# Gated linear attention followed by Sinkhorn-routed top-two expert feed-forward, with residuals

A Trainium2 kernel in raw Bass, and a series of changes to it. Each change is traced through the code, then its result is given.

The kernel normalises the input, runs causal linear attention in groups of four 128-token tiles, and routes every token to a pair of experts. Tokens are scattered by expert pair into `sorted_rows`, so that each tile of 128 rows uses one pair, whose numbers stand in `pair_row`. In the expert phase sync loads rows into four slots, the tensor engine runs `turn_row`, `up`, `turn` and `down`, scalar runs the Relu and `save_hT`, vector runs `save_xT`, `product` and `save_y`, and gpsimd scatters `y`. With `k = 2 * i + e`, each step of the tensor engine's loop issues `up` for `k + 2`, `turn` for `k + 1` and `down` for `k`; `xT`, `relu`, `h` and `hT` have two slots each. Counting semaphores order the engines, and those awaited through `wait` start at `AHEAD`.

## The inputs

The reference program's inputs, by name, type and shape:

~~~text
L0_attn_x: float32 [8, 1024, 128]
L0_attn_qkv_w: float32 [128, 384]
L0_attn_qkv_b: float32 [384]
L0_attn_gate_w: float32 [128, 128]
L0_attn_gate_b: float32 [128]
L0_attn_ln_g: float32 [128]
L0_attn_ln_b: float32 [128]
L0_ffn_router_w: float32 [8, 128]
L0_ffn_router_b: float32 [8]
L0_ffn_temperature: float32 [1]
L0_ffn_wg: float32 [8, 128, 256]
L0_ffn_wp: float32 [8, 128, 256]
L0_ffn_wo: float32 [8, 256, 128]
~~~

## The kernel

This version passes the check below. Parts that the changes do not touch are left out, as marked.

~~~python
from contextlib import ExitStack
import concourse.bass as bass
from concourse import mybir
F32 = mybir.dt.float32
BF16 = mybir.dt.bfloat16
I32 = mybir.dt.int32
U32 = mybir.dt.uint32
ALU = mybir.AluOpType
ACT = mybir.ActivationFunctionType
AX_X = mybir.AxisListType.X
LN_EPS = 1e-5
DEN_EPS = 1e-6
GATE_EPS = 1e-8
SINKHORN_ITERS = 3
TEMP_MIN = 0.1
BIG = 4.0
AHEAD = 4
def sparse_block_kernel(nc, x, qkv_w, qkv_b, gate_w, gate_b, ln_g, ln_b,
                        router_w, router_b, temperature, wg, wp, wo, out):
    P = nc.NUM_PARTITIONS
    B, T, D = x.shape
    E, _, FF = wg.shape
    C = T // P
    NT = B * C
    G = 4
    GW = G * P
    NG = NT // G
    GB = C // G
    D1 = D + 1
    FB = FF // P
    NTOK = NT * P
    K = E * (E - 1) // 2
    TILES = 4
    NS = -(-(NT + K - 1) // TILES) * TILES
    ROW = D + 3
    KB = 7
# ... lines 37 to 39 left out
    sorted_rows = nc.dram_tensor("sorted_rows", (NS * P, ROW), F32).ap()
    expert_out = nc.dram_tensor("expert_out", (NTOK + NS * P, D), F32).ap()
    with ExitStack() as ctx:
        def sb(name, shape, dt=F32):
            return ctx.enter_context(nc.sbuf_tensor(name, shape, dt))
        def sem(name):
            return ctx.enter_context(nc.semaphore(name))
# ... lines 47 to 75 left out
        rtemp = sb("rtemp", [P, 1])
        w_gp = sb("w_gp", [P, E, 2 * FF])
        w_o = sb("w_o", [P, E, FB, D])
        stats = sb("stats", [P, NT, 6])
        m_sum = sb("m_sum", [P, NT])
# ... lines 81 to 102 left out
        w_high = sb("w_high", [P, NT])
        expert_no = sb("expert_no", [P, E])
        class_no = sb("class_no", [P, K])
        pair_of = sb("pair_of", [P, 2, K])
        part_no = sb("part_no", [P, 1])
        empty_row = sb("empty_row", [P, NS])
        ones_h = sb("ones_h", [P, P], BF16)
        before_h = sb("before_h", [P, P], BF16)
        wide = sb("wide", [P, 2 * K * NT])
        slot_w = wide[:, 0:K * NT].rearrange("p (k t) -> p k t", t=NT)
        member = wide[:, K * NT:3 * K * NT // 2].bitcast(BF16).rearrange("p (k t) -> p k t", t=NT)
        tile_before = wide[0:NT, 3 * K * NT // 2:2 * K * NT].bitcast(BF16).rearrange("p (k t) -> p k t", t=NT)
        tile_sum = sb("tile_sum", [NT, K], BF16)
        class_sum = sb("class_sum", [K, 1], I32)
        class_tiles = sb("class_tiles", [K, 1], I32)
        class_tilesf = sb("class_tilesf", [K, 1])
        bounds_r = sb("bounds_r", [K, 2, K])
        bounds = sb("bounds", [P, 2, K])
        bounds_w = sb("bounds_w", [P, K])
        slot = sb("slot", [P, NT])
        slot_u = sb("slot_u", [P, NT], U32)
        in_class = sb("in_class", [P, 2, K])
        is_class = sb("is_class", [P, K])
        pairs_w = sb("pairs_w", [P, 2, K])
        pairs = sb("pairs", [P, 2])
        pair_row = sb("pair_row", [1, P, 2], I32)
        zeros = sb("zeros", [P, ROW])
        xr = sb("xr", [P, G, D])
        th, sg, kg, ek, rk, eq, rq = (wide[:, a * GW:(a + 1) * GW] for a in range(7))
        kp = sb("kp", [P, 2, G, P])
        qp = sb("qp", [P, 2, G, P])
        v1 = sb("v1", [P, 2, G, D1])
        ktok = sb("ktok", [P, G, P])
        scores = sb("scores", [P, 2, G, P])
        state = sb("state", [P, C, D1])
        den = sb("den", [P, G])
        rden = sb("rden", [P, G])
        row = sb("row", [P, TILES, ROW])
        xT = sb("xT", [P, 2, P])
        y = sb("y", [P, TILES, D])
        e_tmp = sb("e_tmp", [P, TILES])
        y_row = sb("y_row", [P, TILES], U32)
        relu = sb("relu", [P, 2, FF])
        h = sb("h", [P, 2, FF])
        hT = sb("hT", [P, 2, FB, P])
        psum = ctx.enter_context(nc.psum_tensor("psum", [P, 8, 512], F32))
        x_in = [sem("x_in0"), sem("x_in1")]
        w_loaded = sem("w_loaded")
        ew_loaded = sem("ew_loaded")
        const_ready = sem("const_ready")
        prep_pe = sem("prep_pe")
# ... lines 154 to 160 left out
        scattered = sem("scattered")
        row_in = [sem(f"row_in{q}") for q in range(TILES)]
        y_out = [sem(f"y_out{q}") for q in range(TILES)]
        y_back = [sem(f"y_back{b}") for b in range(B)]
# ... lines 165 to 167 left out
        def steps(names):
            return [sem(name) for name in names.split()]
        pool_steps = z_kept, zT_kept, xr_done, base_ready = steps("z_kept zT_kept xr_done base_ready")
        act_steps = (zT_saved, th_done, ek_done, rq_done, kt_saved, s_saved, relu_done, hT_saved) = steps(
            "zT_saved th_done ek_done rq_done kt_saved s_saved relu_done hT_saved")
        dve_steps = (z_ready, logit_saved, za_ready, sg_done, kg_done, kp_done, qp_done, v_saved, a_masked, o_used,
                     rden_step, h_done, xT_ready, y_saved, row_step) = steps(
            "z_ready logit_saved za_ready sg_done kg_done kp_done qp_done v_saved a_masked o_used "
            "rden_step h_done xT_ready y_saved row_step")
        pe_steps = (zT_ready, logit_ready, g_ready, k_ready, q_ready, v_ready, a_ready, kt_ready, s_ready, o_ready,
                    row_turned, gu_ready, hT_ready, wo_done) = steps(
            "zT_ready logit_ready g_ready k_ready q_ready v_ready a_ready kt_ready s_ready o_ready "
            "row_turned gu_ready hT_ready wo_done")
        def start(eng, mine):
            for s in mine:
                eng.sem_inc(s, AHEAD)
        def wait(eng, s, count):
            if not isinstance(count, int) or count > 0:
                eng.wait_ge(s, count + AHEAD)
        def loop_and_last(eng, n, body):
            with eng.Fori(0, n - 1) as i:
                body(i, False)
            body(n - 1, True)
        WQ, WK, WV, WG = (slice(i * D, (i + 1) * D) for i in range(4))
        PAIRS = B // 2
        NCONST = 7 + 6 + 2 * (E - 1) + 3
        ROUND = 11
        ROW_SHIFTED, ROW_SUMMED, TOKEN_MAX, DIAG, COL_SHIFTED, COL_SUMMED = 2, 3, 5, 7, 9, 10
        def route_step(s, place=0):
            return 2 + ROUND * s + place
        MEMBER_STEP = route_step(SINKHORN_ITERS) + 4 + 11 + 1 + 6 + 14
        TILE_SUM_STEP = MEMBER_STEP + 1
        TILE_BEFORE_STEP = TILE_SUM_STEP + 1
        BOUNDS_STEP = TILE_BEFORE_STEP + 4
        SLOTS_STEP = BOUNDS_STEP + 6
        PAIRS_STEP = SLOTS_STEP + 4
        PAIR_ROW_STEP = PAIRS_STEP + 1
        ROUTE_PE_TILES = 3 * SINKHORN_ITERS + 1
        ROUTE_PE_CLASSES = ROUTE_PE_TILES + 1
        ROUTE_PE_BOUNDS = ROUTE_PE_CLASSES + 2
        ROUTE_PE_PAIRS = ROUTE_PE_BOUNDS + 1
        block = ctx.enter_context(nc.Block())
        @block.sync
        def _(sp):
            def load_x(b, j):
                sp.dma_start(xs[:, bass.ds(b * C, C), :], x_view[bass.ds(b, 1)]
                             .rearrange("a p c d -> p (a c) d")).then_inc(x_in[j], 16)
            load_x(0, 0)
            load_x(1, 1)
            with sp.Fori(1, PAIRS) as i:
                for j in range(2):
                    sp.wait_ge(x_in[j], 16 * i)
                    load_x(2 * i + j, j)
            sp.dma_start(w_gp[:, :, 0:FF], wg.rearrange("e d f -> d e f")).then_inc(ew_loaded, 16)
            sp.dma_start(w_gp[:, :, FF:2 * FF], wp.rearrange("e d f -> d e f")).then_inc(ew_loaded, 16)
            sp.dma_start(w_o[:, :, :, :], wo.rearrange("e (b p) d -> p e b d", p=P)).then_inc(ew_loaded, 16)
            sp.wait_ge(const_ready, NCONST)
            sp.dma_start(sorted_rows.rearrange("(n p) r -> p n r", p=P),
                         zeros[:].unsqueeze(1).to_broadcast([P, NS, ROW])).then_inc(cleared, 16)
            def load_row(m, q):
                i = m * TILES + q
                wait(sp, relu_done, 2 * (i - TILES + 1))
                wait(sp, row_step, 2 * (i - TILES + 1))
                sp.dma_start(row[:, q, :], sorted_rows.rearrange("(n p) r -> n p r", p=P)[bass.ds(i, 1)]
                             .rearrange("a p r -> p (a r)")).then_inc(row_in[q], 16)
            sp.wait_ge(scattered, 16 * NT)
            for q in range(TILES):
                load_row(0, q)
            with sp.Fori(1, NS // TILES) as m:
                for q in range(TILES):
                    load_row(m, q)
            for q in range(TILES):
                sp.wait_ge(y_out[q], 16 * (NS // TILES))
            for b in range(B):
                sp.dma_start(rows[:, b * C:(b + 1) * C, 0:D],
                             expert_out[b * T:(b + 1) * T, :].rearrange("(c p) d -> p c d", p=P))\
                  .then_inc(y_back[b], 16)
        @block.gpsimd
        def _(pool):
            start(pool, pool_steps)
            pool.memset(ones[:], 1.0).then_inc(const_ready, 1)
            pool.memset(ones_h[:], 1.0).then_inc(const_ready, 1)
            pool.memset(ident[:], 0.0).then_inc(const_ready, 1)
            pool.memset(causal[:], 1.0).then_inc(const_ready, 1)
            pool.memset(before_h[:], 1.0).then_inc(const_ready, 1)
            pool.memset(v1[:], 1.0).then_inc(const_ready, 1)
            pool.memset(zeros[:], 0.0).then_inc(const_ready, 1)
            def count_up(out, pattern, base, per_partition=0):
                pool.iota(out, pattern=pattern, base=base, channel_multiplier=per_partition,
                          allow_small_or_imprecise_dtypes=True).then_inc(const_ready, 1)
# ... lines 258 to 262 left out
            count_up(rows[:, :, D + 2], [[P, NT]], 1, 1)
            first = 0
            for e in range(E - 1):
                count_up(pair_of[:, 0, first:first + E - 1 - e], [[0, E - 1 - e]], e)
                count_up(pair_of[:, 1, first:first + E - 1 - e], [[1, E - 1 - e]], e + 1)
                first += E - 1 - e
            pool.wait_ge(const_ready, NCONST - 3)
            pool.affine_select(out=ident[:], in_=ident[:], compare_op=ALU.not_equal, fill=1.0, base=0,
# ... lines 271 to 275 left out
            with pool.Fori(0, PAIRS) as i:
                for gl in range(2 * GB):
                    n = 2 * GB * i + gl
                    wait(pool, z_ready, n + 1)
                    pool.tensor_copy(rows[:, bass.ds(n * G, G), 0:D], z[:, gl % 2]).then_inc(z_kept, 1)
                    wait(pool, zT_saved, n + 1)
                    pool.tensor_copy(zT[:, bass.ds(n * G, G), :], zTg[:, gl % 2]).then_inc(zT_kept, 1)
            pool.wait_ge(prep_dve, 8)
            with pool.Fori(0, NG) as n:
                tiles = bass.ds(n * G, G)
                wait(pool, base_ready, n)
                pool.tensor_tensor(xr[:], xs[:, tiles, :], r1p[:, tiles].unsqueeze(2).to_broadcast([P, G, D]),
                                   ALU.mult).then_inc(xr_done, 1)
                wait(pool, xr_done, n + 1)
                pool.tensor_tensor(xs[:, tiles, :], xr[:], mr[:, tiles].unsqueeze(2).to_broadcast([P, G, D]),
                                   ALU.subtract).then_inc(base_ready, 1)
            pool.wait_ge(cleared, 16)
            wait(pool, z_kept, NG)
            pool.wait_ge(route_dve, SLOTS_STEP)
            for i in range(NT):
                pool.indirect_dma_start(sorted_rows, bass.IndirectOffsetOnAxis(ap=slot_u[:, i:i + 1], axis=0),
                                        rows[:, i, :], None).then_inc(scattered, 16)
            with pool.Fori(0, NS // TILES) as m:
                for q in range(TILES):
                    wait(pool, y_saved, m * TILES + q + 1)
                    pool.sem_inc(y_going, 1)
                    pool.indirect_dma_start(expert_out,
                                            bass.IndirectOffsetOnAxis(ap=y_row[:, q:q + 1], axis=0),
                                            y[:, q, :], None).then_inc(y_out[q], 16)
        @block.scalar
        def _(act):
# ... lines 307 to 338 left out
            def tanh_gate(n):
                wait(act, g_ready, n + 1)
                wait(act, sg_done, n)
                act.activation(th, psum[:, 0, :], ACT.Tanh, bias=hbg[:], scale=0.5).then_inc(th_done, 1)
            def exp_query(n):
                wait(act, q_ready, n + 1)
                wait(act, qp_done, n)
                act.activation(eq, psum[:, 2, :], ACT.Exp, bias=bias_col[:, 0:1])
                act.activation(rq, psum[:, 2, :], ACT.Relu, bias=bias_col[:, 0:1]).then_inc(rq_done, 1)
            def exp_key(n):
                wait(act, kg_done, n + 1)
                wait(act, kp_done, n)
                act.activation(ek, kg, ACT.Exp)
                act.activation(rk, kg, ACT.Relu).then_inc(ek_done, 1)
            def copy_state(b, hb, c):
                cb = G * hb + c
                if cb == C - 1:
                    return
                wait(act, s_ready, (C - 1) * b + cb + 1)
                wait(act, o_ready, GB * b + hb - 1 + (1 if cb + 1 == G else 0))
                act.activation(state[:, cb + 1, :], psum[:, 5, 0:D1], ACT.Copy).then_inc(s_saved, 1)
            def batch(b, is_last):
                for hb in range(GB):
                    n = GB * b + hb
                    ahead = not (is_last and hb == GB - 1)
                    wait(act, kt_ready, n + 1)
                    wait(act, s_ready, (C - 1) * b + G * hb)
                    act.activation(ktok[:], psum[:, 3, :].rearrange("p (g t) -> p g t", g=G), ACT.Copy)\
                       .then_inc(kt_saved, 1)
                    copy_state(b, hb, 0)
                    if ahead:
                        tanh_gate(n + 1)
                    copy_state(b, hb, 1)
                    copy_state(b, hb, 2)
                    if ahead:
                        exp_query(n + 1)
                        exp_key(n + 1)
                    copy_state(b, hb, 3)
            act.wait_ge(prep_dve, 8)
            tanh_gate(0)
            exp_query(0)
            exp_key(0)
            loop_and_last(act, B, batch)
            def save_hT(k, kb):
                wait(act, hT_ready, k + 1)
                act.activation(hT[:, kb], psum[:, 2 + kb, 0:FF].rearrange("p (b t) -> p b t", b=FB),
                               ACT.Copy).then_inc(hT_saved, 1)
            def expert(m, q, e):
                k = 2 * (m * TILES + q) + e
                wait(act, gu_ready, k + 1)
                act.activation(relu[:, e, :], psum[:, e, 0:FF], ACT.Relu,
                               scale=row[:, q, D + e:D + e + 1]).then_inc(relu_done, 1)
                if not (isinstance(k, int) and k == 0):
                    save_hT(k - 1, 1 - e)
            def four_tiles(m):
                for q in range(TILES):
                    for e in range(2):
                        expert(m, q, e)
            four_tiles(0)
            with act.Fori(1, NS // TILES) as m:
                four_tiles(m)
            save_hT(2 * NS - 1, 1)
            for b in range(B):
                act.wait_ge(total, b + 1)
                act.dma_start(out_view[b], xs[:, b * C:(b + 1) * C, :]).then_inc(stored, 16)
            act.wait_ge(stored, 16 * B)
        @block.vector
        def _(dve):
            start(dve, dve_steps)
            dve.wait_ge(w_loaded, 16 * 10)
            dve.wait_ge(const_ready, NCONST)
            dve.tensor_scalar(w_in[:, WQ], w_raw[:, WQ], g_col[:], None, ALU.mult)
            dve.tensor_scalar(w_in[:, 2 * D:4 * D], w_raw[:, 2 * D:4 * D], g_col[:], None, ALU.mult)\
               .then_inc(prep_dve, 1)
            dve.tensor_scalar(b_wide[:], ones[:], b_col[:], None, ALU.mult)
            dve.tensor_scalar(w_in[:, WK], w_raw[:, WK], g_col[:], 0.5, ALU.mult, ALU.mult).then_inc(prep_dve, 1)
# ... lines 415 to 423 left out
            with dve.Fori(0, PAIRS) as i:
                for j in range(2):
                    dve.wait_ge(x_in[j], 16 * (i + 1))
                    for c in range(C):
                        ti = (2 * i + j) * C + c
                        last = dve.bn_stats(stats[:, bass.ds(ti, 1), :].rearrange("p a d -> p (a d)"),
                                            xs[:, bass.ds(ti, 1), :].rearrange("p a d -> p (a d)"))
            stat = [0]
            def stat_link(*these):
                stat[0] += 1
                these[-1].then_inc(stat_step, 1)
                dve.wait_ge(stat_step, stat[0])
# ... lines 436 to 453 left out
            def save_logits(b, j):
                wait(dve, logit_ready, GB * (b + 1))
                tiles = bass.ds(b * C, C)
                dve.tensor_tensor(gate[:, tiles, :], psum[:, 2 + j, 0:C * E].rearrange("p (c e) -> p c e", e=E),
                                  sq[:, 1, tiles].unsqueeze(2).to_broadcast([P, C, E]), ALU.mult)\
                   .then_inc(logit_saved, 1)
            def normalise(n, hb):
                wait(dve, zT_ready, n - 1)
                wait(dve, z_kept, n - 1)
                for t in range(G):
                    ti = n * G + t
                    last = dve.tensor_scalar(z[:, hb, t, :], xs[:, bass.ds(ti, 1), :].rearrange("p a d -> p (a d)"),
                                             mean[:, bass.ds(ti, 1)], r12[:, bass.ds(ti, 1)],
                                             ALU.subtract, ALU.mult)
                last.then_inc(z_ready, 1)
            def pair_of_batches(i, first):
                for j in range(2):
                    normalise(2 * GB * i + GB * j, 0)
                    normalise(2 * GB * i + GB * j + 1, 1)
                    if not (first and j == 0):
                        save_logits(2 * i + j - 1, 1 - j)
            pair_of_batches(0, True)
            with dve.Fori(1, PAIRS) as i:
                pair_of_batches(i, False)
            save_logits(B - 1, 1)
            chain = [0]
            def link(ins):
                chain[0] += 1
                ins.then_inc(route_dve, 1)
                dve.wait_ge(route_dve, chain[0])
            def over_e(a):
                return a.unsqueeze(2).to_broadcast([P, NT, E])
            def by_batch(a):
                return a.rearrange("p (b c) e -> p b c e", c=C)
            def over_c(a):
                return a.rearrange("p (b e) -> p b e", e=E).unsqueeze(2).to_broadcast([P, B, C, E])
            wait(dve, logit_saved, B)
            link(dve.tensor_tensor(rA[:], gate[:], rb[:].unsqueeze(1).to_broadcast([P, NT, E]), ALU.add))
# ... lines 492 to 525 left out
            def top(src, vmax, onehot):
                link(dve.tensor_reduce(vmax, src, AX_X, ALU.max))
                link(dve.tensor_tensor(rB[:], src, over_e(vmax), ALU.is_ge))
                link(dve.tensor_tensor(rB[:], rB[:], ranks, ALU.mult))
                link(dve.tensor_reduce(v64[:], rB[:], AX_X, ALU.max))
                link(dve.tensor_tensor(onehot, rB[:], over_e(v64[:]), ALU.is_equal))
# ... lines 532 to 541 left out
            link(dve.tensor_tensor(gate[:], gate[:], over_e(u64[:]), ALU.mult))
            numbers = expert_no[:].unsqueeze(1).to_broadcast([P, NT, E])
            link(dve.tensor_tensor(rB[:], rA[:], ranks, ALU.mult))
            link(dve.tensor_reduce(t64[:], rB[:], AX_X, ALU.max))
            link(dve.tensor_tensor(rC[:], rB[:], over_e(t64[:]), ALU.is_equal))
            link(dve.tensor_tensor(rB[:], rC[:], gate[:], ALU.mult))
            link(dve.tensor_reduce(rows[:, :, D], rB[:], AX_X, ALU.add))
            link(dve.tensor_tensor(rB[:], rA[:], numbers, ALU.mult))
            link(dve.tensor_reduce(u64[:], rB[:], AX_X, ALU.max))
            link(dve.tensor_tensor(rC[:], rB[:], over_e(u64[:]), ALU.is_equal))
# ... lines 552 to 567 left out
            link(dve.tensor_scalar(class_tiles[:], class_sum[:], P.bit_length() - 1, None, ALU.arith_shift_right))
            link(dve.tensor_copy(class_tilesf[:], class_tiles[:]))
            dve.tensor_scalar(bounds_r[:, 1, :], causal[0:K, 0:K], class_tilesf[:], None, ALU.mult)
            link(dve.tensor_scalar(bounds_r[:, 0, :], before_h[0:K, 0:K], class_tilesf[:], None, ALU.mult))
            assert chain[0] == BOUNDS_STEP
            dve.wait_ge(route_pe, ROUTE_PE_BOUNDS)
            link(dve.tensor_copy(bounds[:].rearrange("p a k -> p (a k)"), psum[:, 2, 0:2 * K]))
            link(dve.tensor_scalar(bounds_w[:], bounds[:, 0, :], float(P), None, ALU.mult))
            for g in range(K // KB):
                classes = slice(g * KB, (g + 1) * KB)
                last = dve.tensor_tensor(slot_w[:, classes, :],
                                         psum[:, 4 + g, 0:KB * NT].rearrange("p (k t) -> p k t", t=NT),
                                         bounds_w[:, classes].unsqueeze(2).to_broadcast([P, KB, NT]), ALU.add)
            link(last)
            link(dve.tensor_tensor(slot_w, slot_w, member, ALU.mult))
            link(dve.tensor_reduce(slot[:], slot_w.rearrange("p k t -> p t k"), AX_X, ALU.add))
            link(dve.tensor_copy(slot_u[:], slot[:]))
            assert chain[0] == SLOTS_STEP
            link(dve.tensor_scalar(in_class[:], bounds[:], part_no[:], None, ALU.is_le))
            link(dve.tensor_tensor(is_class[:], in_class[:, 0, :], in_class[:, 1, :], ALU.subtract))
            link(dve.tensor_tensor(pairs_w[:], pair_of[:], is_class[:].unsqueeze(1).to_broadcast([P, 2, K]),
                                   ALU.mult))
            link(dve.tensor_reduce(pairs[:], pairs_w[:], AX_X, ALU.add))
            assert chain[0] == PAIRS_STEP
            dve.wait_ge(route_pe, ROUTE_PE_PAIRS)
            link(dve.tensor_copy(pair_row[:].rearrange("o t a -> o a t"),
                                 psum[0:1, 3, 0:2 * P].rearrange("o (a t) -> o a t", a=2)))
            assert chain[0] == PAIR_ROW_STEP
            def finish(n):
                wait(dve, o_ready, n + 1)
                for j in range(2):
                    o2 = psum[:, 6 + j, 0:2 * D1].rearrange("p (k x) -> p k x", x=D1)
                    last = dve.tensor_scalar(den[:, 2 * j:2 * j + 2].unsqueeze(2), o2[:, :, D:D1], DEN_EPS, None,
                                             ALU.add)
                last.then_inc(rden_step, 1)
                wait(dve, rden_step, 2 * n + 1)
                dve.reciprocal(rden[:], den[:]).then_inc(rden_step, 1)
                wait(dve, rden_step, 2 * n + 2)
                wait(dve, base_ready, n + 1)
                for t in range(G):
                    o = psum[:, 6 + t // 2, (t % 2) * D1:(t % 2) * D1 + D]
                    acc = xs[:, bass.ds(n * G + t, 1), :].rearrange("p a d -> p (a d)")
                    last = dve.scalar_tensor_tensor(acc, o, rden[:, t:t + 1], acc, ALU.mult, ALU.add)
                last.then_inc(o_used, 1)
            def fetch_zT(n, hb):
                wait(dve, v_ready, n - 1)
                dve.tensor_copy(zTg[:, hb], zT[:, bass.ds(n * G, G), :]).then_inc(za_ready, 1)
            def group(n, hb, is_last=False):
                wait(dve, th_done, n + 1)
                dve.tensor_scalar(sg, th, 1.0, None, ALU.add).then_inc(sg_done, 1)
                wait(dve, k_ready, n + 1)
                wait(dve, sg_done, n + 1)
                wait(dve, ek_done, n)
                dve.scalar_tensor_tensor(kg, psum[:, 1, :], hbk[:], sg, ALU.add, ALU.mult)\
                   .then_inc(kg_done, 1)
                wait(dve, rq_done, n + 1)
                if not is_last:
                    fetch_zT(n + 1, 1 - hb)
                wait(dve, o_ready, n - 1)
                dve.scalar_tensor_tensor(qp[:, hb].rearrange("p g t -> p (g t)"), eq, 1.0, rq,
                                         ALU.min, ALU.add).then_inc(qp_done, 1)
                wait(dve, ek_done, n + 1)
                dve.scalar_tensor_tensor(kp[:, hb].rearrange("p g t -> p (g t)"), ek, 1.0, rk,
                                         ALU.min, ALU.add).then_inc(kp_done, 1)
                wait(dve, v_ready, n + 1)
                dve.tensor_tensor(v1[:, hb, :, 0:D], psum[:, 3, :].rearrange("p (g d) -> p g d", g=G),
                                  bv[:].unsqueeze(1).to_broadcast([P, G, D]), ALU.add).then_inc(v_saved, 1)
            def mask(n, hb):
                wait(dve, a_ready, n + 1)
                dve.tensor_tensor(scores[:, hb], psum[:, 4, :].rearrange("p (g t) -> p g t", g=G),
                                  causal[:].unsqueeze(1).to_broadcast([P, G, P]), ALU.mult).then_inc(a_masked, 1)
            wait(dve, zT_kept, NG)
            wait(dve, logit_ready, NG)
            fetch_zT(0, 0)
            group(0, 0)
            mask(0, 0)
            group(1, 1)
            finish(0)
            mask(1, 1)
            def batch(b, is_last):
                for hb in range(GB):
                    n = GB * b + hb
                    group(n, hb, is_last and hb == GB - 1)
                    finish(n - 1)
                    mask(n, hb)
            with dve.Fori(1, B - 1) as b:
                batch(b, False)
            batch(B - 1, True)
            finish(NG - 1)
            def save_xT(i, j):
                wait(dve, row_turned, i + 1)
                dve.tensor_copy(xT[:, j, :], psum[:, 6, 0:P]).then_inc(xT_ready, 1)
            def product(k, e):
                wait(dve, relu_done, k + 1)
                dve.tensor_tensor(h[:, e, :], relu[:, e, :], psum[:, e, FF:2 * FF], ALU.mult).then_inc(h_done, 1)
            def row_numbers(m, q):
                i = m * TILES + q
                dve.wait_ge(row_in[q], 16 * (m + 1))
                if not (isinstance(m, int) and m == 0):
                    dve.wait_ge(y_out[q], 16 * m)
                number = row[:, q, D + 2:D + 3]
                dve.tensor_scalar(e_tmp[:, q:q + 1], number, 0.0, empty_row[:, bass.ds(i, 1)], ALU.is_equal, ALU.mult)\
                   .then_inc(row_step, 1)
                wait(dve, row_step, 2 * i + 1)
                dve.scalar_tensor_tensor(y_row[:, q:q + 1], e_tmp[:, q:q + 1], -1.0, number, ALU.add, ALU.add)\
                   .then_inc(row_step, 1)
            def save_y(i, q):
                wait(dve, wo_done, 2 * (i + 1))
                dve.tensor_copy(y[:, q, :], psum[:, 4 + q % 2, 0:D]).then_inc(y_saved, 1)
            def four_tiles(m, is_first, is_last):
                for q in range(TILES):
                    i = m * TILES + q
                    product(2 * i, 0)
                    row_numbers(m, q)
                    product(2 * i + 1, 1)
                    if not (is_first and q == 0):
                        save_y(i - 1, (q - 1) % TILES)
                    if not (is_last and q >= TILES - 2):
                        save_xT(i + 2, q % 2)
            wait(dve, o_used, NG)
            save_xT(0, 0)
            save_xT(1, 1)
            four_tiles(0, True, False)
            with dve.Fori(1, NS // TILES - 1) as m:
                four_tiles(m, False, False)
            four_tiles(NS // TILES - 1, False, True)
            save_y(NS - 1, TILES - 1)
            for b in range(B):
                dve.wait_ge(y_back[b], 16)
                tiles = slice(b * C, (b + 1) * C)
                dve.tensor_tensor(xs[:, tiles, :], xs[:, tiles, :], rows[:, tiles, 0:D], ALU.add).then_inc(total, 1)
        @block.tensor
        def _(pe):
# ... lines 701 to 709 left out
            def turn_z(n, hb):
                wait(pe, z_ready, n + 1)
                wait(pe, zT_saved, n - 1)
                for t in range(G):
                    last = pe.transpose(psum[:, hb, t * P:(t + 1) * P], z[:, hb, t, :], ident[:])
                last.then_inc(zT_ready, 1)
            def score(b, j, hb):
                n = GB * b + hb
                wait(pe, zT_saved, n + 1)
                if hb == 0:
                    wait(pe, logit_saved, b - 1)
                for t in range(G):
                    c = G * hb + t
                    last = pe.matmul(psum[:, 2 + j, c * E:(c + 1) * E], zTg[:, hb, t, :], rwT[:],
                                     start=True, stop=True)
                last.then_inc(logit_ready, 1)
            def pair_of_batches(i, is_last):
                for j in range(2):
                    for hb in range(GB):
                        n = GB * (2 * i + j) + hb
                        if not (is_last and j == 1 and hb == GB - 1):
                            turn_z(n + 1, 1 - hb)
                        score(2 * i + j, j, hb)
# ... lines 733 to 749 left out
            for g in range(K // KB):
                classes = slice(g * KB, (g + 1) * KB)
                place = psum[:, 4 + g, 0:KB * NT]
                pe.matmul(place, before_h[:], member[:, classes, :].rearrange("p k t -> p (k t)"),
                          start=True, stop=False)
                last = pe.matmul(place, ones_h[0:NT, :], tile_before[:, classes, :].rearrange("p k t -> p (k t)"),
                                 start=False, stop=True)
            last.then_inc(route_pe, 1)
            pe.wait_ge(route_dve, BOUNDS_STEP)
# ... lines 759 to 783 left out
            def group(b, hb, last_group):
                n = GB * b + hb
                wait(pe, kp_done, n + 1)
                wait(pe, qp_done, n + 1)
                wait(pe, a_masked, n)
                for c in range(G):
                    last = pe.matmul(psum[:, 4, c * P:(c + 1) * P], kp[:, hb, c, :], qp[:, hb, c, :],
                                     start=True, stop=True)
                last.then_inc(a_ready, 1)
                wait(pe, v_saved, n + 1)
                for c in range(G):
                    last = pe.transpose(psum[:, 3, c * P:(c + 1) * P], kp[:, hb, c, :], ident[:])
                last.then_inc(kt_ready, 1)
                for c, what in enumerate("gkqv"):
                    cb = G * hb + c
                    if not last_group:
                        project(n + 1, 1 - hb, what)
                    if c == 0:
                        wait(pe, kt_saved, n + 1)
                    if cb < C - 1:
                        wait(pe, s_saved, (C - 1) * b + cb)
                        pe.matmul(psum[:, 5, 0:D1], ktok[:, c, :], v1[:, hb, c, :],
                                  start=(cb == 0), stop=True, skip_group_check=True).then_inc(s_ready, 1)
                wait(pe, a_masked, n + 1)
                wait(pe, o_used, n)
                for c in range(G):
                    cb = G * hb + c
                    o = psum[:, 6 + c // 2, (c % 2) * D1:(c % 2 + 1) * D1]
                    last = pe.matmul(o, scores[:, hb, c, :], v1[:, hb, c, :], start=True, stop=(cb == 0))
                    if cb > 0:
                        wait(pe, s_saved, (C - 1) * b + cb)
                        last = pe.matmul(o, qp[:, hb, c, :], state[:, cb, :], start=False, stop=True)
                last.then_inc(o_ready, 1)
            for what in "gkqv":
                project(0, 0, what)
            def batch(b, is_last):
                for hb in range(GB):
                    group(b, hb, is_last and hb == GB - 1)
            loop_and_last(pe, B, batch)
            def turn_row(m, q):
                pe.wait_ge(row_in[q], 16 * (m + 1))
                pe.transpose(psum[:, 6, 0:P], row[:, q, 0:D], ident[:]).then_inc(row_turned, 1)
            def experts_of(i, tiles):
                _, numbers = nc.values_load_multi_w_load_instructions(
                    pair_row[:].rearrange("o t a -> o (t a)")[:, bass.ds(2 * i, 2 * tiles)],
                    engines=[mybir.EngineType.PE], min_val=0, max_val=E - 1, bass_reorder=False,
                    skip_runtime_bounds_check_because="a sum of at most one of pair_of's entries, all below E")
                return numbers
            def up(i, e, j, number):
                if e == 0:
                    wait(pe, xT_ready, i + 1)
                weights = w_gp[:, bass.ds(number, 1), :].rearrange("p a f -> p (a f)")
                pe.matmul(psum[:, e, :], xT[:, j, :], weights, start=True, stop=True).then_inc(gu_ready, 1)
            def turn(k, e):
                wait(pe, h_done, k + 1)
                for f in range(FB):
                    last = pe.transpose(psum[:, 2 + e, f * P:(f + 1) * P], h[:, e, f * P:(f + 1) * P], ident[:])
                last.then_inc(hT_ready, 1)
            def down(i, e, j, number):
                wait(pe, hT_saved, 2 * i + e + 1)
                if e == 0:
                    wait(pe, y_saved, i - 1)
                for f in range(FB):
                    weights = w_o[:, bass.ds(number, 1), f, :].rearrange("p a d -> p (a d)")
                    last = pe.matmul(psum[:, 4 + j, 0:D], hT[:, e, f, :], weights,
                                     start=(e == 0 and f == 0), stop=(e == 1 and f == FB - 1))
                last.then_inc(wo_done, 1)
            def four_tiles(m, is_last):
                numbers = experts_of(m * TILES, TILES + 1)
                for q in range(TILES):
                    for e in range(2):
                        i = m * TILES + q
                        ends = is_last and q == TILES - 1
                        if not ends:
                            up(i + 1, e, (q + 1) % 2, numbers[2 * (q + 1) + e])
                        if not (ends and e == 1):
                            turn(2 * i + e + 1, 1 - e)
                        down(i, e, q % 2, numbers[2 * q + e])
                        if e == 0 and not (is_last and q >= TILES - 2):
                            turn_row(m + (q + 2) // TILES, (q + 2) % TILES)
            pe.wait_ge(ew_loaded, 48)
            wait(pe, o_used, NG)
            first = experts_of(0, 1)
            turn_row(0, 0)
            wait(pe, xT_ready, 1)
            turn_row(0, 1)
            up(0, 0, 0, first[0])
            up(0, 1, 0, first[1])
            turn(0, 0)
            loop_and_last(pe, NS // TILES, four_tiles)
_INS = ["L0_attn_x", "L0_attn_qkv_w", "L0_attn_qkv_b", "L0_attn_gate_w", "L0_attn_gate_b", "L0_attn_ln_g",
        "L0_attn_ln_b", "L0_ffn_router_w", "L0_ffn_router_b", "L0_ffn_temperature", "L0_ffn_wg", "L0_ffn_wp",
        "L0_ffn_wo"]
def kernel(**inputs):
    import numpy as np
    import concourse.bacc as bacc
    from concourse.bass_utils import run_bass_kernel_spmd
    nc = bacc.Bacc("TRN2", target_bir_lowering=False, num_devices=1)
    arrays, args = {}, []
    for name in _INS:
        a = np.ascontiguousarray(inputs[name])
        arrays["in_" + name] = a
        args.append(nc.dram_tensor("in_" + name, a.shape, mybir.dt.from_np(a.dtype), kind="ExternalInput").ap())
    shape = arrays["in_L0_attn_x"].shape
    out = nc.dram_tensor("out", shape, F32, kind="ExternalOutput").ap()
    sparse_block_kernel(nc, *args, out)
    r = run_bass_kernel_spmd(nc, [arrays], core_ids=[0])
    return r.results[0]["out"]
~~~

## The check

Each version is built for the chip and then run in the instruction-level simulator with its race detector on. The run must end, and the outputs must be finite and agree with the reference within bounds. A version can fail by a data race (a PSUM bank conflict among them), a semaphore race, a deadlock, NaN or inf, wrong values, a read of memory that it has not written, or a refusal by the build. The simulator fills memory that was never written with NaN and refuses most reads of bytes that still belong to an earlier tile.

## Change 1, to the kernel above

~~~diff
--- before.py
+++ after.py
@@ -381,11 +381,15 @@
             loop_and_last(act, B, batch)
             def save_hT(k, kb):
                 wait(act, hT_ready, k + 1)
+                wait(act, wo_done, k - 1)
                 act.activation(hT[:, kb], psum[:, 2 + kb, 0:FF].rearrange("p (b t) -> p b t", b=FB),
                                ACT.Copy).then_inc(hT_saved, 1)
             def expert(m, q, e):
                 k = 2 * (m * TILES + q) + e
                 wait(act, gu_ready, k + 1)
+                wait(act, h_done, k - 1)
+                if e == 0:
+                    act.wait_ge(row_in[q], 16 * (m + 1))
                 act.activation(relu[:, e, :], psum[:, e, 0:FF], ACT.Relu,
                                scale=row[:, q, D + e:D + e + 1]).then_inc(relu_done, 1)
                 if not (isinstance(k, int) and k == 0):
~~~

The change adds a wait on `wo_done` to `save_hT`, and waits on `h_done` and, for `e == 0`, on `row_in[q]` to `expert`. Two things are to be checked: whether each count the scalar engine now waits for is reached without needing one of its own later instructions, and whether `row_in[q]` stays at `16 * (m + 1)` until that wait has passed.

`save_hT(k, kb)` first waits for `hT_ready` at `k + 1`, raised by `turn` of `k`. In the tensor engine's program `down` of `k - 2` stands before that `turn`, so the `k - 1` increments of `wo_done` belong to matmuls already issued. At `k` of 0 and 1 the counts are -1 and 0, and `wait` emits nothing. `expert` first waits for `gu_ready` at `k + 1`, raised by `up` of `k`. Before that `up` stands `turn` of `k - 2`, which itself waits for `h_done` at `k - 1`. Likewise `up` with `e == 0` waits for `xT_ready` at `i + 1`, which follows `turn_row` of tile `i`, and that waited for `row_in[q]` at `16 * (m + 1)`. None of the three counts needs a later scalar instruction.

`row_in[q]` is raised only by `load_row`, 16 per load. The next load of slot `q` is for tile `i + 4`; its `wait(sp, relu_done, 2 * (i - TILES + 1))` then asks for `2 * (i + 1)`, which includes both activations of tile `i`. Both stand behind the new wait, so the value holds until scalar has passed it.

Verdict: it passes the check.

Result: the version passed the check.

## Change 2, on top of change 1

~~~diff
--- before.py
+++ after.py
@@ -381,7 +381,6 @@
             loop_and_last(act, B, batch)
             def save_hT(k, kb):
                 wait(act, hT_ready, k + 1)
-                wait(act, wo_done, k - 1)
                 act.activation(hT[:, kb], psum[:, 2 + kb, 0:FF].rearrange("p (b t) -> p b t", b=FB),
                                ACT.Copy).then_inc(hT_saved, 1)
             def expert(m, q, e):
~~~

The change removes the wait on `wo_done` from `save_hT`, which leaves the wait on `hT_ready` there. Two things are to be checked: whether `hT_ready` at `k + 1` implies that the matmuls of `down` two steps earlier have finished reading `hT[:, kb]`, and whether that order also holds at the first steps and across iterations of the tensor engine's loop.

`hT[:, kb]` is written by `save_hT` of `k - 2`, read by the matmuls of `down` of `k - 2`, and written again by `save_hT` of `k`. `hT_ready` reaches `k + 1` by the increment on the last transpose of `turn` of `k`. In the tensor engine's program, step `k - 2` issues `down` of `k - 2`, and step `k - 1` then issues `up` of `k + 1` and `turn` of `k`. The Trainium skill's page "TensorE: Matmul & The Clock Gate" states that matmuls start and complete in program order, and that a transpose is a matmul with `transpose_mode` on. So that increment comes after the reads of `hT[:, kb]` have ended.

`turn(0, 0)` stands before the loop and `turn` of 1 in step 0; no `down` stands before either of them, so there is no earlier reader. `turn` of 2 is in step 1, behind `down` of 0. An iteration ends with `turn` of `8 * m + 8` and `down` of `8 * m + 7`; the next one starts with `up` of `8 * m + 10` and `turn` of `8 * m + 9`, behind that `down`. The last call, for `2 * NS - 1`, follows `down` of `2 * NS - 3` in the same way.

Verdict: it passes the check.

Result: the version passed the check.

## Change 3, to the kernel above

~~~diff
--- before.py
+++ after.py
@@ -125,7 +125,7 @@
         is_class = sb("is_class", [P, K])
         pairs_w = sb("pairs_w", [P, 2, K])
         pairs = sb("pairs", [P, 2])
-        pair_row = sb("pair_row", [1, P, 2], I32)
+        pair_row = sb("pair_row", [1, 2, P], I32)
         zeros = sb("zeros", [P, ROW])
         xr = sb("xr", [P, G, D])
         th, sg, kg, ek, rk, eq, rq = (wide[:, a * GW:(a + 1) * GW] for a in range(7))
@@ -226,6 +226,7 @@
                          zeros[:].unsqueeze(1).to_broadcast([P, NS, ROW])).then_inc(cleared, 16)
             def load_row(m, q):
                 i = m * TILES + q
+                wait(sp, row_turned, i - TILES + 1)
                 wait(sp, relu_done, 2 * (i - TILES + 1))
                 wait(sp, row_step, 2 * (i - TILES + 1))
                 sp.dma_start(row[:, q, :], sorted_rows.rearrange("(n p) r -> n p r", p=P)[bass.ds(i, 1)]
@@ -381,6 +382,7 @@
             loop_and_last(act, B, batch)
             def save_hT(k, kb):
                 wait(act, hT_ready, k + 1)
+                wait(act, wo_done, k - 1)
                 act.activation(hT[:, kb], psum[:, 2 + kb, 0:FF].rearrange("p (b t) -> p b t", b=FB),
                                ACT.Copy).then_inc(hT_saved, 1)
             def expert(m, q, e):
@@ -590,8 +592,7 @@
             link(dve.tensor_reduce(pairs[:], pairs_w[:], AX_X, ALU.add))
             assert chain[0] == PAIRS_STEP
             dve.wait_ge(route_pe, ROUTE_PE_PAIRS)
-            link(dve.tensor_copy(pair_row[:].rearrange("o t a -> o a t"),
-                                 psum[0:1, 3, 0:2 * P].rearrange("o (a t) -> o a t", a=2)))
+            link(dve.tensor_copy(pair_row[:].rearrange("o a t -> o (a t)"), psum[0:1, 3, 0:2 * P]))
             assert chain[0] == PAIR_ROW_STEP
             def finish(n):
                 wait(dve, o_ready, n + 1)
@@ -656,9 +657,11 @@
             finish(NG - 1)
             def save_xT(i, j):
                 wait(dve, row_turned, i + 1)
+                wait(dve, gu_ready, 2 * (i - 1))
                 dve.tensor_copy(xT[:, j, :], psum[:, 6, 0:P]).then_inc(xT_ready, 1)
             def product(k, e):
                 wait(dve, relu_done, k + 1)
+                wait(dve, hT_ready, k - 1)
                 dve.tensor_tensor(h[:, e, :], relu[:, e, :], psum[:, e, FF:2 * FF], ALU.mult).then_inc(h_done, 1)
             def row_numbers(m, q):
                 i = m * TILES + q
@@ -821,54 +824,54 @@
                     group(b, hb, is_last and hb == GB - 1)
             loop_and_last(pe, B, batch)
             def turn_row(m, q):
+                i = m * TILES + q
                 pe.wait_ge(row_in[q], 16 * (m + 1))
+                wait(pe, xT_ready, i)
                 pe.transpose(psum[:, 6, 0:P], row[:, q, 0:D], ident[:]).then_inc(row_turned, 1)
-            def experts_of(i, tiles):
-                _, numbers = nc.values_load_multi_w_load_instructions(
-                    pair_row[:].rearrange("o t a -> o (t a)")[:, bass.ds(2 * i, 2 * tiles)],
-                    engines=[mybir.EngineType.PE], min_val=0, max_val=E - 1, bass_reorder=False,
-                    skip_runtime_bounds_check_because="a sum of at most one of pair_of's entries, all below E")
-                return numbers
-            def up(i, e, j, number):
+            def expert_of(i, e):
+                return pe.value_load(pair_row[0:1, e, bass.ds(i, 1)], min_val=0, max_val=E - 1)
+            def up(i, e, j):
+                k = 2 * i + e
+                weights = w_gp[:, bass.ds(expert_of(i, e), 1), :].rearrange("p a f -> p (a f)")
                 if e == 0:
                     wait(pe, xT_ready, i + 1)
-                weights = w_gp[:, bass.ds(number, 1), :].rearrange("p a f -> p (a f)")
+                wait(pe, h_done, k - 1)
                 pe.matmul(psum[:, e, :], xT[:, j, :], weights, start=True, stop=True).then_inc(gu_ready, 1)
             def turn(k, e):
                 wait(pe, h_done, k + 1)
+                wait(pe, hT_saved, k - 1)
                 for f in range(FB):
                     last = pe.transpose(psum[:, 2 + e, f * P:(f + 1) * P], h[:, e, f * P:(f + 1) * P], ident[:])
                 last.then_inc(hT_ready, 1)
-            def down(i, e, j, number):
-                wait(pe, hT_saved, 2 * i + e + 1)
+            def down(i, e, j):
+                k = 2 * i + e
+                no = expert_of(i, e)
+                wait(pe, hT_saved, k + 1)
                 if e == 0:
                     wait(pe, y_saved, i - 1)
                 for f in range(FB):
-                    weights = w_o[:, bass.ds(number, 1), f, :].rearrange("p a d -> p (a d)")
+                    weights = w_o[:, bass.ds(no, 1), f, :].rearrange("p a d -> p (a d)")
                     last = pe.matmul(psum[:, 4 + j, 0:D], hT[:, e, f, :], weights,
                                      start=(e == 0 and f == 0), stop=(e == 1 and f == FB - 1))
                 last.then_inc(wo_done, 1)
             def four_tiles(m, is_last):
-                numbers = experts_of(m * TILES, TILES + 1)
                 for q in range(TILES):
                     for e in range(2):
                         i = m * TILES + q
                         ends = is_last and q == TILES - 1
                         if not ends:
-                            up(i + 1, e, (q + 1) % 2, numbers[2 * (q + 1) + e])
+                            up(i + 1, e, (q + 1) % 2)
                         if not (ends and e == 1):
                             turn(2 * i + e + 1, 1 - e)
-                        down(i, e, q % 2, numbers[2 * q + e])
+                        down(i, e, q % 2)
                         if e == 0 and not (is_last and q >= TILES - 2):
                             turn_row(m + (q + 2) // TILES, (q + 2) % TILES)
             pe.wait_ge(ew_loaded, 48)
             wait(pe, o_used, NG)
-            first = experts_of(0, 1)
             turn_row(0, 0)
-            wait(pe, xT_ready, 1)
             turn_row(0, 1)
-            up(0, 0, 0, first[0])
-            up(0, 1, 0, first[1])
+            up(0, 0, 0)
+            up(0, 1, 0)
             turn(0, 0)
             loop_and_last(pe, NS // TILES, four_tiles)
 _INS = ["L0_attn_x", "L0_attn_qkv_w", "L0_attn_qkv_b", "L0_attn_gate_w", "L0_attn_gate_b", "L0_attn_ln_g",
~~~

The change stores `pair_row` as `[1, 2, P]`, replaces `experts_of` with one `value_load` per use in `expert_of`, and adds or moves waits in the expert phase. Two things are to be checked: whether `expert_of(i, e)` reads the element that the new `tensor_copy` wrote for that tile and expert, and whether the waits in `turn_row`, `up`, `turn`, `save_xT` and `load_row` form no cycle.

The source `psum[0:1, 3, 0:2 * P]` holds expert `a` of tile `t` at `a * P + t`. The copy's destination is now `pair_row` flattened by `"o a t -> o (a t)"`, which keeps those addresses. `expert_of(i, e)` reads `pair_row[0:1, e, bass.ds(i, 1)]`, address `e * P + i`: expert `e` of tile `i`. The copy is closed by `link` before any `finish`, and the tensor engine waits for `o_used` at `NG` before its first load.

Each wait asks for what its engine's path already requires. `up` of `k` follows `turn` of `k - 2`, which waited for `h_done` at `k - 1`. `turn` of `k` follows `down` of `k - 2`, which waited for `hT_saved` at `k - 1`. `turn_row` of tile `i + 2` follows `up(i + 1, 0, ...)`, which waited for `xT_ready` at `i + 2`; in `turn_row(0, 1)` the count is 1, which `save_xT(0, 0)` raises after `turn_row(0, 0)`, as the removed `wait(pe, xT_ready, 1)` asked. `save_xT` of `i` follows `product` of `2 * i - 3`, whose Relu waited for `gu_ready` at `2 * (i - 1)`. `load_row`'s `relu_done` implies its `row_turned`. `product` and `save_hT` ask for `turn` and `down` of `k - 2`, issued before `up` and `turn` of `k`. No circle exists.

Verdict: it passes the check.

Result: the version passed the check.

## Change 4, on top of change 3

~~~diff
--- before.py
+++ after.py
@@ -388,6 +388,9 @@
             def expert(m, q, e):
                 k = 2 * (m * TILES + q) + e
                 wait(act, gu_ready, k + 1)
+                wait(act, h_done, k - 1)
+                if e == 0:
+                    act.wait_ge(row_in[q], 16 * (m + 1))
                 act.activation(relu[:, e, :], psum[:, e, 0:FF], ACT.Relu,
                                scale=row[:, q, D + e:D + e + 1]).then_inc(relu_done, 1)
                 if not (isinstance(k, int) and k == 0):
~~~

The change makes `expert` on the scalar engine wait on `h_done` and, for `e == 0`, on `row_in[q]` before its activation. Two things are to be checked: whether `h_done` reaches `k - 1` without the vector engine needing the activation that is held, and whether no later `load_row` can raise `row_in[q]` before the scalar engine has passed its wait.

`expert` reaches the new waits only after `wait(act, gu_ready, k + 1)`, so `up` of `k` has completed. That `up` contains `wait(pe, h_done, k - 1)` before its matmul. `h_done` has therefore already counted `product` of `k - 2`, the last reader of `relu[:, e, :]`. `product` of `k - 2` waits for `relu_done` at `k - 1`, which is activation `k - 2`, two before the one that is held. At `k` of 0 and 1, `four_tiles(0)` passes the integers -1 and 0, and `wait` emits nothing.

`row_in[q]` stands at `16 * (m + 1)` once tile `i = 4 * m + q` is loaded. `turn_row` waited for that value, `save_xT` waited for the transpose through `row_turned`, and `up` with `e == 0` waited for `xT_ready` at `i + 1`, so the value is there when scalar asks. The next writer is `load_row` of tile `i + 4`. It waits for `relu_done` at `2 * (i + 1)`, and the two activations of tile `i` needed for that count are issued after scalar's wait. The semaphore cannot move before the wait has passed.

Verdict: it passes the check.

Result: the version passed the check.

## Change 5, on top of change 4

~~~diff
--- before.py
+++ after.py
@@ -664,7 +664,6 @@
                 dve.tensor_copy(xT[:, j, :], psum[:, 6, 0:P]).then_inc(xT_ready, 1)
             def product(k, e):
                 wait(dve, relu_done, k + 1)
-                wait(dve, hT_ready, k - 1)
                 dve.tensor_tensor(h[:, e, :], relu[:, e, :], psum[:, e, FF:2 * FF], ALU.mult).then_inc(h_done, 1)
             def row_numbers(m, q):
                 i = m * TILES + q
~~~

The change removes the wait on `hT_ready` from `product`, which leaves the wait on `relu_done` before `h[:, e, :]` is written. Two things are to be checked: whether `relu_done` at `k + 1` implies that the transposes of `turn` two steps earlier have finished reading `h[:, e, :]`, and whether the same order holds for the steps before the loop and across its iterations.

`h[:, e, :]` is written by `product` of `k - 2`, read by the transposes of `turn` of `k - 2`, and written again by `product` of `k`. `relu_done` at `k + 1` means activation `k` is done; it waited for `gu_ready` at `k + 1`, raised by the matmul of `up` of `k`. The tensor engine issues `turn` of `k - 2` in step `k - 3` and `up` of `k` in step `k - 2`. The Trainium skill's page "TensorE: Matmul & The Clock Gate" states that matmuls complete in program order and that a transpose is a matmul, so the transposes have read `h[:, e, :]` before `gu_ready` rises.

`product` of 0 and 1 write slots with no earlier reader. For `k` of 2, `turn(0, 0)` stands before `loop_and_last` and `up` of 2 opens step 0. For `k` of 3, `turn` of 1 is in step 0 and `up` of 3 in step 1. Across iterations, `turn` of `8 * m + 8` is issued at `q` of 3 and `e` of 1, and `up` of `8 * m + 10` opens the next iteration. Every rewrite of `h` follows its last read.

Verdict: it passes the check.

Result: the version passed the check.
